# A change to a kernel

A Trainium2 kernel in Tile for eight cores. Each change is traced through the code before it is run; then its result is given, and at the end why.

## The inputs

From the reference program:

~~~python
kernel_name = 'mk_flamingo_gated_d1_seqx_r4_356c52'
~~~

The reference program's inputs, by name, type and shape, before any split over the cores:

~~~text
x: bfloat16 [32, 128, 512]
ctx_2048: bfloat16 [32, 128, 512]
g_xattn: bfloat16 [1]
g_ffn: bfloat16 [1]
L0_xattn_q_w: bfloat16 [512, 512]
L0_xattn_q_b: bfloat16 [512]
L0_xattn_k_w: bfloat16 [512, 512]
L0_xattn_k_b: bfloat16 [512]
L0_xattn_v_w: bfloat16 [512, 512]
L0_xattn_v_b: bfloat16 [512]
L0_xattn_k_img_w: bfloat16 [512, 512]
L0_xattn_k_img_b: bfloat16 [512]
L0_xattn_v_img_w: bfloat16 [512, 512]
L0_xattn_v_img_b: bfloat16 [512]
L0_xattn_o_w: bfloat16 [512, 512]
L0_xattn_o_b: bfloat16 [512]
L0_xattn_norm_q_w: bfloat16 [512]
L0_xattn_norm_k_w: bfloat16 [512]
L0_xattn_norm_k_img_w: bfloat16 [512]
L0_ffn_W_fc: bfloat16 [2048, 512]
L0_ffn_W_proj: bfloat16 [512, 2048]
~~~

## The kernel

This version passes the check below.

~~~python
from contextlib import ExitStack
import numpy as np
import concourse.tile as tile
from concourse import mybir
from concourse.libnrt import PhysicalAddress, get_dma_mask_from_physical, logical_to_physical_core_id
from concourse.masks import make_identity
F32 = mybir.dt.float32
BF16 = mybir.dt.bfloat16
U16 = mybir.dt.uint16
ALU = mybir.AluOpType
ACTF = mybir.ActivationFunctionType
AX = mybir.AxisListType
ALL = ("core_a", "core_b", "hbm")
P = 128
NB = 4
D = 512
HID = 2048
ET_ = mybir.EngineType
EPS32 = float(np.finfo(np.float32).eps)
SCALE = 1.0 / float(np.sqrt(32.0))
def input_shard_spec():
    return {
        "x": (ALL, None, None),
        "ctx_2048": (ALL, None, None),
        "L0_ffn_W_fc": (ALL, None),
        "L0_ffn_W_proj": (None, ALL),
    }
ORDER = """
ab1:D as1 sg1:D km1:x xst0 km0:s xst1 sgs1 tg1 xrs0:A xn0 xtp0 xrs1:G tg ksq1 xT0:D ksq0 xn1:D wqk qm0:s xtp1
mask1 kr0:A kn0 kr1:A kn1 xT1:D vm0:s ktp1 vc0 qsq0 ktp0 qr0:A qn0:A qtp0 kT1:A xst2 kT0:A qm1:x qT0:A xst3
qsq1 obt S0 qr1:A val1:G xrs2:A res1 M00 vm2:x ab2:D M01 M02 qn1:A M03 km3:x vc2 mtp0 neg0:D qtp1 xrs3:G ST0
ksq3 as2 qT1:A kr3:A E02 tpw1 km2:x xn2:G E03 E00 E01 xtp2 mine1:A res0 kn3 S1 ksq2 L0 rLa0 mask2 xT2:D M12
M11 rLb0 U0 send1 qm2:x M10 M13 vm1:s kr2:A aT0 mtp1 sg2:D xn3:G vc1 op0 neg1:D kn2 qsq2 ST1 xtp3 qr2:A x10
xT3:D qn2:A ktp2 qtp2 kT2:D qT2:D res2 E11 E10 E12 ktp3 qm3:x sgs2 E13 st0 S2 kT3:A M22 qsq3 val2:G rs0:G M23
M21 L1 qr3:A M20 rLa1 qn3:A U1 tpw2 rLb1 vm3:s qtp3 vc3 mtp2 yn0:G neg2:D qT3:A ytp0 aT1 ST2 yT0:D mine2:A E22
op1 E20 F01:s x11 E23 E21 R01 send2 F02:x res3 st1 S3 M33 M31 rs1:A L2 U2 M32 M30 F00:x R02 F03:s rLa2 rLb2
yn1:G aT2 H02 H01 R03 mtp3 ytp1 op2 yT1:A neg3:D x12 ST3 E30 G02:G E31 E33 E32 F10:x H03 F12:s R00 st2 R12 H00
R10 G03:G G00:D G01:D F11:x F13:s rs2:A R13 L3 R11 fs0:x H10 H12 rLa3 fb0 yn2:D rLb3 U3 G12:G H13 aT3 y00:s
sp0 ytp2 op3 H11 yT2:A ra0 x13 F21:x st3 R21 F20:s y01:x rs3:G H21 G13:G yn3 G21:D r20 G11:D ytp3 o00 G10:G
yT3:D R20 o01 F23:s R23 F33:x fs1:x e01 R33 F32:s F31:s fb1 R32 R31 sp1 H33 F30:x G33:D F22:s H23 H32 H31
y11:x ra1 G23:G r21 y10:x H20 G31:D G20:D R30 R22 H22 G32:G H30 G22:G G30:G fs3:x fs2:x y20:s o11 fb2 sp2 o10
fb3 sp3 ra2 r22 e11 o20 y21:x y30:s o21 e20 e21 ra3 r23 o30 y31:x e30 o31 e31
"""
def kernel(tc, ins, outs):
    nc = tc.nc
    out = outs[0]
    x, ctx = ins["x"], ins["ctx_2048"]
    with (
        tc.sbuf_pool(name="const", bufs=1) as cp,
        tc.sbuf_pool(name="work", bufs=2) as wp,
        tc.psum_pool(name="ps", bufs=1) as pp,
        tc.manual_schedule(engines={ET_.PE, ET_.DVE, ET_.Activation, ET_.Pool}),
    ):
        def psum(tag, shape, name, dt=F32):
            return pp.tile(shape, dt, name=name, tag=tag or "x", bufs=4)
        ctx2 = ctx.rearrange("b t d -> (b t) d")
        xv = x.rearrange("b t d -> t b d")
        ctxT = [cp.tile([P, 4, 256], BF16, name=f"ctxT{h}") for h in range(2)]
        wT = {nm: cp.tile([P, 4, 512], BF16, name="wT_" + nm) for nm in "kqvo"}
        x_sb = [cp.tile([P, 2, D], BF16, name=f"x_sb{h}") for h in range(2)]
        wf = cp.tile([P, 2, 8, 64], BF16, name="wf")
        wpj = cp.tile([P, 4, 4, 64], BF16, name="wpj")
        bias = {nm: cp.tile([P, D], BF16, name="bias_" + nm) for nm in "vo"}
        b_row = {nm: cp.tile([P, D], BF16, name="b_row_" + nm) for nm in "kq"}
        for nm in "kq":
            nc.vector.memset(b_row[nm][:], 0.0)
        nw = {nm: cp.tile([P, D], BF16, name="norm_" + nm) for nm in "kq"}
        full = {"k": "k_img", "q": "q", "v": "v_img", "o": "o"}
        def load_weight(k):
            nc.sync.dma_start_transpose(out=wT[k][:], in_=ins[f"L0_xattn_{full[k]}_w"][:, :])
        def load_row(dst, src):
            nc.sync.dma_start(out=dst[:], in_=src[None, :].to_broadcast((P, D)))
        def load_bias(k):
            load_row(bias[k], ins[f"L0_xattn_{full[k]}_b"])
        def load_ctx(h):
            nc.sync.dma_start_transpose(out=ctxT[h][:], in_=ctx2[256 * h : 256 * h + 256, :])
        def load_x(h):
            nc.sync.dma_start(out=x_sb[h][:], in_=xv[:, 2 * h : 2 * h + 2, :])
        load_ctx(0)
        nc.sync.dma_start(out=wf[:], in_=ins["L0_ffn_W_fc"].rearrange("(j p) (g e) -> p j g e", p=P, e=64))
        load_weight("k")
        nc.sync.dma_start(out=b_row["k"][0:1, :], in_=ins["L0_xattn_k_img_b"][None, :])
        load_x(0)
        load_weight("q")
        nc.sync.dma_start(out=b_row["q"][0:1, :], in_=ins["L0_xattn_q_b"][None, :])
        load_row(nw["k"], ins["L0_xattn_norm_k_img_w"])
        load_row(nw["q"], ins["L0_xattn_norm_q_w"])
        load_weight("v")
        load_bias("v")
        load_ctx(1)
        load_x(1)
        load_weight("o")
        load_bias("o")
        nc.sync.dma_start(out=wpj[:], in_=ins["L0_ffn_W_proj"].rearrange("(c p) (g e) -> p c g e", p=P, e=64))
        nc.scalar.preload_act_table_set("natural_log_exp_and_others")
        ident = cp.tile([P, P], BF16, name="ident")
        make_identity(nc, ident[:])
        g_sb = cp.tile([P, 2], BF16, name="g_sb")
        nc.gpsimd.dma_start(out=g_sb[:, 0:1], in_=ins["g_xattn"][None, :].to_broadcast((P, 1)))
        nc.gpsimd.dma_start(out=g_sb[:, 1:2], in_=ins["g_ffn"][None, :].to_broadcast((P, 1)))
        ones = cp.tile([P, P], BF16, name="ones")
        nc.vector.memset(ones[:], 1.0)
        inv32 = cp.tile([P, 1], F32, name="inv32")
        nc.vector.memset(inv32[:], 1.0 / 32.0)
        mhalf = cp.tile([P, 1], F32, name="mhalf")
        nc.vector.memset(mhalf[:], -0.5)
        eps_t = {v: cp.tile([P, 1], F32, name=f"eps{k}") for k, v in enumerate((1e-5, 1e-6, EPS32))}
        for v, t in eps_t.items():
            nc.vector.memset(t[:], v)
        Ms = []
        for b in range(NB):
            m = cp.tile([P, 4, P], BF16, name=f"M{b}")
            nc.vector.memset(m[:], 0.0)
            Ms.append(m)
        wps = psum("s", [P, 4, P], "warm")
        for k in range(9):
            nc.tensor.matmul(wps[:], lhsT=Ms[0][:, 0, :], rhs=Ms[0][:], start=True, stop=True)
        wqk_bc = cp.tile([P, D], BF16, name="wqk_bc")
        tg = cp.tile([P, 2], F32, name="tg")
        obias = cp.tile([P, D], F32, name="obias")
        x1 = [cp.tile([P, D], F32, name=f"x1_{b}") for b in range(NB)]
        xnT = [cp.tile([P, 4, P], BF16, name=f"xnT{b}") for b in range(NB)]
        kT = [cp.tile([P, 4, P], BF16, name=f"kT{b}") for b in range(NB)]
        qT = [cp.tile([P, 4, P], BF16, name=f"qT{b}") for b in range(NB)]
        V = [cp.tile([P, D], BF16, name=f"V{b}") for b in range(NB)]
        xn2T = [cp.tile([P, 4, P], BF16, name=f"xn2T{b}") for b in range(NB)]
        o_sb = [cp.tile([P, D], BF16, name=f"o_sb{b}") for b in range(NB)]
        mine1 = cp.tile([P, 2, 4, P], BF16, name="mine1")
        mine2 = cp.tile([P, 2, 4, P], BF16, name="mine2")
        every1 = cp.tile([P, 8, 1024], BF16, name="every1")
        every2 = cp.tile([P, 8, 1024], BF16, name="every2")
        W1 = every1[:].rearrange("p r (j c h) -> p r j c h", j=2, c=4)
        W2 = every2[:].rearrange("p r (j d) -> p r j d", j=2)
        def rstd_of(e, dst, src, eps, scale=1.0):
            if e == "G":
                nc.gpsimd.tensor_scalar(out=dst, in0=src, scalar1=scale, scalar2=eps, op0=ALU.mult, op1=ALU.add)
                nc.gpsimd.tensor_tensor(out=dst, in0=dst, in1=mhalf[:], op=ALU.pow)
            else:
                nc.scalar.activation(out=dst, in_=src, func=ACTF.Ln, bias=eps_t[eps][:], scale=scale)
                nc.scalar.activation(out=dst, in_=dst, func=ACTF.Exp, scale=-0.5)
        def small(name, w=1):
            return wp.tile([P, w], F32, name=name, tag=name, bufs=4)
        def copy(e, dst, src):
            if e == "A":
                nc.scalar.activation(out=dst, in_=src, func=ACTF.Copy)
            else:
                nc.vector.tensor_copy(out=dst, in_=src)
        ENG = {None: nc.vector, "D": nc.vector, "G": nc.gpsimd}
        xs = [x_sb[b // 2][:, b % 2, :] for b in range(NB)]
        steps = ORDER.split()
        T = {}
        ops = {}
        def op(f):
            ops[f.__name__] = f
            return f
        def transposed(src, t, name):
            tp = psum(t, [P, 4, P], name, BF16)
            for dk in range(4):
                nc.tensor.transpose(tp[:, dk, :], src[:, dk * P : (dk + 1) * P], ident[:])
            return tp
        def layernorm_stats(src, k):
            st = small("st", 6)
            nc.vector.bn_stats(out=st[:], in_=src)
            T[k] = small("mv", 2)
            nc.vector.bn_aggr(out=T[k][:], in_=st[:])
        def layernorm_rstd(e, k, kr):
            T[kr] = small("rs")
            rstd_of(e, T[kr][:], T[k][:, 1:2], 1e-5)
        def layernorm_apply(e, src, k, kr, kn):
            T[kn] = wp.tile([P, D], BF16, name="xn", tag="xn", bufs=3)
            ENG[e].tensor_scalar(out=T[kn][:], in0=src, scalar1=T[k][:, 0:1], scalar2=T[kr][:], op0=ALU.subtract, op1=ALU.mult)
        @op
        def wqk(b, q, e, t):
            nc.gpsimd.tensor_tensor(out=wqk_bc[:], in0=nw["k"][:], in1=nw["q"][:], op=ALU.mult)
        @op
        def tga(b, q, e, t):
            nc.scalar.activation(out=tg[:], in_=g_sb[:], func=ACTF.Exp, scale=2.0)
        @op
        def tgd(b, q, e, t):
            nc.vector.tensor_scalar(out=tg[:], in0=tg[:], scalar1=1.0, scalar2=None, op0=ALU.add)
            nc.vector.reciprocal(out=tg[:], in_=tg[:])
            nc.vector.tensor_scalar(out=tg[:], in0=tg[:], scalar1=-2.0, scalar2=1.0, op0=ALU.mult, op1=ALU.add)
        @op
        def obt(b, q, e, t):
            nc.vector.tensor_scalar(out=obias[:], in0=bias["o"][:], scalar1=tg[:, 0:1], scalar2=None, op0=ALU.mult)
        @op
        def res(b, q, e, t):
            nc.gpsimd.tensor_tensor(out=x1[b][:], in0=xs[b], in1=obias[:], op=ALU.add)
        wsh = {1: wf, 2: wpj}
        mine = {1: mine1, 2: mine2}
        def bc(t):
            return t[:].unsqueeze(2).to_broadcast((P, 16, 64))
        def w3(k):
            return wsh[k][:].rearrange("p a g e -> p (a g) e")
        def w_part(e, k, nm, func, keep, put):
            T[nm, k] = wp.tile([P, 16, 64], BF16, name=nm, tag=nm, bufs=2)
            if e == "D":
                src, dst = w3(k).bitcast(U16), T[nm, k][:].bitcast(U16)
                nc.vector.tensor_scalar(out=dst, in0=src, scalar1=keep, scalar2=put, op0=ALU.bitwise_and, op1=ALU.bitwise_or)
            else:
                nc.scalar.activation(out=T[nm, k][:], in_=w3(k), func=func)
        @op
        def ab(k, q, e, t):
            w_part(e, k, "ab", ACTF.Abs, 0x7FFF, 0)
        @op
        def sg(k, q, e, t):
            w_part(e, k, "sg", ACTF.Sign, 0x8000, 0x3F80)
        @op
        def wscale(k, q, e, t):
            asum = small("asum", 16)
            nc.vector.tensor_reduce(out=asum[:], in_=w3(k), axis=AX.X, op=ALU.add, apply_absolute_value=True)
            T["sc", k] = wp.tile([P, 16], BF16, name="sc", tag="sc", bufs=2)
            nc.vector.tensor_scalar(out=T["sc", k][:], in0=asum[:], scalar1=1.0 / 64.0, scalar2=1e-8, op0=ALU.mult, op1=ALU.max)
            T["th", k] = small("th", 16)
            nc.vector.tensor_scalar(out=T["th", k][:], in0=T["sc", k][:], scalar1=0.501953125, scalar2=None, op0=ALU.mult)
        @op
        def mask(k, q, e, t):
            ENG[e].tensor_tensor(out=T["ab", k][:], in0=T["ab", k][:], in1=bc(T["th", k]), op=ALU.is_gt)
        @op
        def sgs(k, q, e, t):
            nc.gpsimd.tensor_tensor(out=T["sg", k][:], in0=T["sg", k][:], in1=bc(T["sc", k]), op=ALU.mult)
        @op
        def val(k, q, e, t):
            ENG[e].tensor_tensor(out=T["ab", k][:], in0=T["ab", k][:], in1=T["sg", k][:], op=ALU.mult)
        @op
        def tpw(k, q, e, t):
            qv = T["ab", k][:].rearrange("p (j g) e -> p j (g e)", j=4 if k == 2 else 2)
            T["tpw", k] = psum(t, [P, 2, 4, P], "tpw", BF16)
            for j in range(2):
                for c in range(4):
                    src = qv[:, c, j * P : (j + 1) * P] if k == 2 else qv[:, j, c * P : (c + 1) * P]
                    nc.tensor.transpose(T["tpw", k][:, j, c, :], src, ident[:])
        @op
        def minew(k, q, e, t):
            copy(e, mine[k][:], T["tpw", k][:])
        @op
        def send(k, q, e, t):
            every = every1 if k == 1 else every2
            if k == 1:
                shared = [every1, every2, *rcv.values()]
                T["cc"] = outer.enter_context(tc.collective(replica_groups=[list(range(8))], shared_outs=[t[:] for t in shared], sems=2 + len(pieces)))
                T["sem"] = dict(zip(pieces, T["cc"].sems[2:]))
            cc = T["cc"]
            cc.remote_dma_broadcast_einops(every[:], mine[k][:].rearrange("p j c h -> p (j c h)"), remote_sem=cc.sems[k - 1], repeat="R p f -> S p R f")
            cc.wait_inc(cc.sems[k - 1], 16, acquire=[every[:]])
        @op
        def xst(b, q, e, t):
            layernorm_stats(xs[b], ("xmv", b))
        @op
        def xrs(b, q, e, t):
            layernorm_rstd(e, ("xmv", b), ("xrs", b))
        @op
        def xn(b, q, e, t):
            layernorm_apply(e, xs[b], ("xmv", b), ("xrs", b), ("xn", b))
        @op
        def xtp(b, q, e, t):
            T["xtp", b] = transposed(T["xn", b], t, "xtp")
        @op
        def xT(b, q, e, t):
            copy(e, xnT[b][:], T["xtp", b][:])
        def proj(k, src, b, t):
            T[k + "m", b] = ps = psum(t, [P, 512], k + "m")
            on_pe = f"{k}c{b}" not in steps
            if on_pe:
                nc.tensor.matmul(ps[:], lhsT=ones[:], rhs=b_row[k][:], start=True, stop=False)
            for dk in range(4):
                nc.tensor.matmul(ps[:], lhsT=src[:, dk, :], rhs=wT[k][:, dk, :], start=dk == 0 and not on_pe, stop=dk == 3)
            T[k, b] = ps
        def ctx_of(b):
            return ctxT[b // 2][:, :, (b % 2) * P : (b % 2 + 1) * P]
        @op
        def km(b, q, e, t):
            proj("k", ctx_of(b), b, t)
        @op
        def qm(b, q, e, t):
            proj("q", xnT[b], b, t)
        def add_bias(k, b):
            T[k, b] = wp.tile([P, D], BF16, name=k + "c", tag="kqc", bufs=4)
            nc.vector.tensor_tensor(out=T[k, b][:], in0=T[k + "m", b][:], in1=bias[k][:], op=ALU.add)
        @op
        def kc(b, q, e, t):
            add_bias("k", b)
        @op
        def qc(b, q, e, t):
            add_bias("q", b)
        def sumsq(k, b):
            sq = wp.tile([P, D], BF16, name="sq", tag="sq", bufs=2)
            T["ss" + k, b] = small("ssq")
            nc.scalar.activation(out=sq[:], in_=T[k, b][:], func=ACTF.Square, accum_out=T["ss" + k, b][:])
        @op
        def ksq(b, q, e, t):
            sumsq("k", b)
        @op
        def qsq(b, q, e, t):
            sumsq("q", b)
        @op
        def kr(b, q, e, t):
            rstd_of(e, T["ssk", b][:], T["ssk", b][:], 1e-6, 1.0 / D)
        @op
        def qr(b, q, e, t):
            rstd_of(e, T["ssq", b][:], T["ssq", b][:], 1e-6, 1.0 / D)
        @op
        def kw(b, q, e, t):
            T["kw", b] = wp.tile([P, D], BF16, name="kw", tag="kw", bufs=2)
            nc.gpsimd.tensor_tensor(out=T["kw", b][:], in0=T["k", b][:], in1=wqk_bc[:], op=ALU.mult)
        def normed(e, k, b, src):
            dst = T[k + "n", b] = wp.tile([P, D], BF16, name="kqn", tag="kqn", bufs=4)
            if e == "A":
                nc.scalar.activation(out=dst[:], in_=src[:], func=ACTF.Copy, scale=T["ss" + k, b][:])
            else:
                nc.vector.tensor_scalar(out=dst[:], in0=src[:], scalar1=T["ss" + k, b][:], scalar2=None, op0=ALU.mult)
        @op
        def kn(b, q, e, t):
            if ("kw", b) in T:
                normed(e, "k", b, T["kw", b])
            else:
                T["kn", b] = wp.tile([P, D], BF16, name="kqn", tag="kqn", bufs=4)
                nc.vector.scalar_tensor_tensor(out=T["kn", b][:], in0=T["k", b][:], scalar=T["ssk", b][:], in1=wqk_bc[:], op0=ALU.mult, op1=ALU.mult)
        @op
        def qn(b, q, e, t):
            normed(e, "q", b, T["q", b])
        @op
        def ktp(b, q, e, t):
            T["ktp", b] = transposed(T["kn", b], t, "ktp")
        @op
        def qtp(b, q, e, t):
            T["qtp", b] = transposed(T["qn", b], t, "qtp")
        @op
        def kTo(b, q, e, t):
            copy(e, kT[b][:], T["ktp", b][:])
        @op
        def qTo(b, q, e, t):
            copy(e, qT[b][:], T["qtp", b][:])
        @op
        def vm(b, q, e, t):
            T["vm", b] = psum(t, [P, 512], "vm")
            for dk in range(4):
                nc.tensor.matmul(T["vm", b][:], lhsT=ctx_of(b)[:, dk, :], rhs=wT["v"][:, dk, :], start=dk == 0, stop=dk == 3)
        @op
        def vc(b, q, e, t):
            nc.vector.tensor_tensor(out=V[b][:], in0=T["vm", b][:], in1=bias["v"][:], op=ALU.add)
        @op
        def S(b, q, e, t):
            T["S", b] = [psum("s", [P, 4, P], "S") for _ in range(4)]
            for ob in range(4):
                for i in range(4):
                    r = slice(32 * i, 32 * i + 32)
                    nc.tensor.matmul(T["S", b][i][:, ob, :], lhsT=qT[b][r, ob, :], rhs=kT[b][r, ob, :], start=True, stop=True, tile_position=(32 * i, 0))
        @op
        def M(b, i, e, t):
            nc.vector.tensor_reduce(out=Ms[b][:, :, 32 * i : 32 * i + 1], in_=T["S", b][i][:], axis=AX.X, op=ALU.max, negate=True)
        @op
        def mtp(b, q, e, t):
            T["mtp", b] = psum(t, [P, 4, P], "mtp", BF16)
            for ob in range(4):
                nc.tensor.transpose(T["mtp", b][:, ob, :], Ms[b][:, ob, :], ident[:])
        @op
        def neg(b, q, e, t):
            T["neg", b] = wp.tile([P, 4, P], BF16, name="negm", tag="negm", bufs=2)
            copy(e, T["neg", b][:], T["mtp", b][:])
        @op
        def ST(b, q, e, t):
            T["E", b] = wp.tile([P, 4, 4, P], BF16, name="E", tag="E", bufs=2)
            T["ST", b] = sts = [psum("s", [P, 4, P], "ST") for _ in range(4)]
            for i in range(4):
                nc.tensor.matmul(sts[i][:], lhsT=ones[32 * i : 32 * i + 1, :], rhs=T["neg", b][32 * i : 32 * i + 1, :, :], start=True, stop=False, tile_position=(32 * i, 0), skip_group_check=True)
            for ob in range(4):
                for i in range(4):
                    r = slice(32 * i, 32 * i + 32)
                    nc.tensor.matmul(sts[i][:, ob, :], lhsT=kT[b][r, ob, :], rhs=qT[b][r, ob, :], start=False, stop=True, tile_position=(32 * i, 0), skip_group_check=True)
        @op
        def E(b, i, e, t):
            nc.scalar.activation(out=T["E", b][:, i], in_=T["ST", b][i][:], func=ACTF.Exp, scale=SCALE)
        @op
        def L(b, q, e, t):
            T["L", b] = psum(t, [P, 4, P], "L")
            for i in range(4):
                nc.tensor.matmul(T["L", b][32 * i : 32 * i + 32, :, :], lhsT=ones[:, 0:32], rhs=T["E", b][:, i], start=True, stop=True, tile_position=(0, 32 * i))
        @op
        def U(b, q, e, t):
            T["U", b] = psum(t, [P, 4, P], "U")
            for ob in range(4):
                for i in range(4):
                    hd = ob * 4 + i
                    nc.tensor.matmul(T["U", b][32 * i : 32 * i + 32, ob, :], lhsT=V[b][:, 32 * hd : 32 * hd + 32], rhs=T["E", b][:, i, ob, :], start=True, stop=True, tile_position=(0, 32 * i))
        @op
        def rLa(b, q, e, t):
            T["rL", b] = wp.tile([P, 4, P], F32, name="rL", tag="rL", bufs=2)
            nc.scalar.activation(out=T["rL", b][:], in_=T["L", b][:], func=ACTF.Ln)
        @op
        def rLb(b, q, e, t):
            nc.scalar.activation(out=T["rL", b][:], in_=T["rL", b][:], func=ACTF.Exp, scale=-1.0)
        @op
        def aT(b, q, e, t):
            T["aT", b] = wp.tile([P, 4, P], BF16, name="aT", tag="aT", bufs=2)
            nc.vector.tensor_tensor(out=T["aT", b][:], in0=T["U", b][:], in1=T["rL", b][:], op=ALU.mult)
        @op
        def opj(b, q, e, t):
            T["op", b] = psum(t, [P, 512], "op")
            for ob in range(4):
                nc.tensor.matmul(T["op", b][:], lhsT=T["aT", b][:, ob, :], rhs=wT["o"][:, ob, :], start=ob == 0, stop=ob == 3)
        @op
        def x1o(b, q, e, t):
            nc.vector.scalar_tensor_tensor(out=x1[b][:], in0=T["op", b][:], scalar=tg[:, 0:1], in1=x1[b][:], op0=ALU.mult, op1=ALU.add)
        @op
        def st(b, q, e, t):
            layernorm_stats(x1[b][:], ("mv", b))
        @op
        def rs(b, q, e, t):
            layernorm_rstd(e, ("mv", b), ("rs", b))
        @op
        def yn(b, q, e, t):
            layernorm_apply(e, x1[b][:], ("mv", b), ("rs", b), ("yn", b))
        @op
        def ytp(b, q, e, t):
            T["ytp", b] = transposed(T["yn", b], t, "ytp")
        @op
        def yT(b, q, e, t):
            copy(e, xn2T[b][:], T["ytp", b][:])
        @op
        def F(b, q, e, t):
            if ("h", b) not in T:
                T["h", b] = wp.tile([P, 16, P], BF16, name="h", tag="h", bufs=4)
                T["h2", b] = wp.tile([P, 16, P], BF16, name="h2", tag="h2", bufs=3)
            T["F", b, q] = psum(t, [P, 4, P], "F")
            for k in range(4):
                kk = 4 * q + k
                for dk in range(4):
                    nc.tensor.matmul(T["F", b, q][:, k, :], lhsT=W1[:, kk // 2, kk % 2, dk, :], rhs=xn2T[b][:, dk, :], start=dk == 0, stop=dk == 3)
        @op
        def R(b, q, e, t):
            T["R", b, q] = wp.tile([P, 4, P], BF16, name="hr", tag="hr", bufs=3)
            nc.scalar.activation(out=T["R", b, q][:], in_=T["F", b, q][:], func=ACTF.Relu)
        @op
        def H(b, q, e, t):
            nc.vector.tensor_tensor(out=T["h", b][:, 4 * q : 4 * q + 4, :], in0=T["R", b, q][:], in1=T["R", b, q][:], op=ALU.mult)
        @op
        def G(b, q, e, t):
            h = T["h", b][:, 4 * q : 4 * q + 4, :]
            ENG[e].tensor_tensor(out=T["h2", b][:, 4 * q : 4 * q + 4, :], in0=h, in1=h, op=ALU.mult)
        @op
        def fs(b, q, e, t):
            T["fs", b] = psum(t, [P, P], "fs")
            for k in range(16):
                g = k % 4
                nc.tensor.matmul(T["fs", b][32 * g : 32 * g + 32, :], lhsT=ones[:, 0:32], rhs=T["h2", b][:, k, :], start=k < 4, stop=k >= 12, tile_position=(0, 32 * g))
        @op
        def fb(b, q, e, t):
            T["fb", b] = wp.tile([P, P], F32, name="fb", tag="fb", bufs=2)
            nc.vector.tensor_copy(out=T["fb", b][:], in_=T["fs", b][:])
        @op
        def sp(b, q, e, t):
            T["sp", b] = psum(t, [P, 1], "sp")
            nc.tensor.matmul(T["sp", b][:], lhsT=T["fb", b][:], rhs=inv32[:], start=True, stop=True)
        @op
        def ra(b, q, e, t):
            T["r2", b] = small("r2")
            rstd_of("A", T["r2", b][:], T["sp", b][:], EPS32, 1.0 / HID)
        @op
        def r2(b, q, e, t):
            nc.vector.tensor_tensor(out=T["r2", b][:], in0=T["r2", b][:], in1=tg[:, 1:2], op=ALU.mult)
        @op
        def y(b, c, e, t):
            T["y", b, c] = psum(t, [P, 256], "y")
            for kk in range(16):
                nc.tensor.matmul(T["y", b, c][:], lhsT=T["h", b][:, kk, :], rhs=W2[:, kk // 2, kk % 2, 256 * c : 256 * c + 256], start=kk == 0, stop=kk == 15)
        @op
        def o(b, c, e, t):
            sl = slice(256 * c, 256 * c + 256)
            nc.vector.scalar_tensor_tensor(out=o_sb[b][:, sl], in0=T["y", b, c][:], scalar=T["r2", b][:], in1=x1[b][:, sl], op0=ALU.mult, op1=ALU.add)
        pieces = {(0, 1): (0, D), (1, 1): (0, D), (2, 0): (0, 256), (2, 1): (256, 512), (3, 0): (0, 256), (3, 1): (256, 512)}
        rcv = {k: cp.tile([P, 7, hi - lo], BF16, name=f"rcv{k[0]}{k[1]}") for k, (lo, hi) in pieces.items()}
        outv = out.rearrange("(r b) t d -> t r b d", r=8)
        @op
        def emit(b, c, e, t):
            lo, hi = pieces[b, c]
            cc, sm, dst = T["cc"], T["sem"][b, c], rcv[b, c]
            (nc.scalar if b == 3 else nc.sync).dma_start(out=outv[:, 0, b, lo:hi], in_=o_sb[b][:, lo:hi])
            for arm in tc.SwitchCoreId([ET_.Pool, ET_.SP], n=128):
                rank = arm.logical % 8
                phys = [logical_to_physical_core_id(arm.logical - rank + r, arm.node_id_4, trn_type="TRN2") for r in range(8)]
                assert phys[rank] == arm.pa.phys
                masks = [get_dma_mask_from_physical(phys[r], phys[0]) for r in range(8)]
                if rank:
                    pa = PhysicalAddress.from_phys(phys[0], node_id=arm.node_id_4)
                    cc.remote_dma(dst[:, rank - 1, :], o_sb[b][:, lo:hi], remote_sem=sm, pid=pa.pnc, routing_id=pa.rid, dma_engine_mask=masks[rank])
                else:
                    if "entered" not in T or T["entered"] == (b, c):
                        T["entered"] = (b, c)
                        cc.wait_entry_barrier(synchronizes=[r[:] for r in rcv.values()])
                    cc.wait_inc(sm, sum(bin(m).count("1") for m in masks[1:]), acquire=[dst[:]])
                    nc.sync.dma_start(out=outv[:, 1:8, b, lo:hi], in_=dst[:])
        alias = {"as": "wscale", "mine": "minew", "kT": "kTo", "qT": "qTo", "op": "opj", "x1": "x1o", "e": "emit"}
        whole = {"wqk": "wqk", "tg1": "tga", "tg": "tgd", "obt": "obt"}
        outer = ExitStack()
        for step in steps:
            nm, *opt = step.split(":")
            eng = next((v for v in opt if v in "DAG"), None)
            tag = next((v for v in opt if v in ("x", "s")), None)
            if nm in whole:
                ops[whole[nm]](0, 0, eng, tag)
                continue
            base = max((k for k in [*ops, *alias] if nm.startswith(k) and nm[len(k) :].isdigit()), key=len)
            idx = [int(v) for v in nm[len(base) :]]
            ops[alias.get(base, base)](idx[0], idx[1] if len(idx) > 1 else 0, eng, tag)
        outer.close()
~~~

## The check

Each version is built for the chip and then run in the instruction-level simulator with its race detector on. The run must end, and the outputs must be finite and agree with the reference within bounds. A version can fail by a data race, a semaphore race, a deadlock, NaN or inf, wrong values, a read of memory that it has not written, or a refusal by the build. The simulator fills memory that was never written with NaN and refuses most reads of bytes that still belong to an earlier tile. Tile gives a tile its slot at its first write; tiles of one tag take their slots in the order in which the code first writes them, while other ready work may be reordered; a deadlock over slots is found when the kernel is built.

## Change 1, to the kernel above

~~~diff
--- before.py
+++ after.py
@@ -17,6 +17,7 @@
 HID = 2048
 ET_ = mybir.EngineType
 EPS32 = float(np.finfo(np.float32).eps)
+LAST_PARTS = 2
 SCALE = 1.0 / float(np.sqrt(32.0))
 def input_shard_spec():
     return {
@@ -26,20 +27,21 @@
         "L0_ffn_W_proj": (None, ALL),
     }
 ORDER = """
-ab1:D as1 sg1:D km1:x xst0 km0:s xst1 sgs1 tg1 xrs0:A xn0 xtp0 xrs1:G tg ksq1 xT0:D ksq0 xn1:D wqk qm0:s xtp1
-mask1 kr0:A kn0 kr1:A kn1 xT1:D vm0:s ktp1 vc0 qsq0 ktp0 qr0:A qn0:A qtp0 kT1:A xst2 kT0:A qm1:x qT0:A xst3
-qsq1 obt S0 qr1:A val1:G xrs2:A res1 M00 vm2:x ab2:D M01 M02 qn1:A M03 km3:x vc2 mtp0 neg0:D qtp1 xrs3:G ST0
-ksq3 as2 qT1:A kr3:A E02 tpw1 km2:x xn2:G E03 E00 E01 xtp2 mine1:A res0 kn3 S1 ksq2 L0 rLa0 mask2 xT2:D M12
-M11 rLb0 U0 send1 qm2:x M10 M13 vm1:s kr2:A aT0 mtp1 sg2:D xn3:G vc1 op0 neg1:D kn2 qsq2 ST1 xtp3 qr2:A x10
-xT3:D qn2:A ktp2 qtp2 kT2:D qT2:D res2 E11 E10 E12 ktp3 qm3:x sgs2 E13 st0 S2 kT3:A M22 qsq3 val2:G rs0:G M23
-M21 L1 qr3:A M20 rLa1 qn3:A U1 tpw2 rLb1 vm3:s qtp3 vc3 mtp2 yn0:G neg2:D qT3:A ytp0 aT1 ST2 yT0:D mine2:A E22
-op1 E20 F01:s x11 E23 E21 R01 send2 F02:x res3 st1 S3 M33 M31 rs1:A L2 U2 M32 M30 F00:x R02 F03:s rLa2 rLb2
-yn1:G aT2 H02 H01 R03 mtp3 ytp1 op2 yT1:A neg3:D x12 ST3 E30 G02:G E31 E33 E32 F10:x H03 F12:s R00 st2 R12 H00
-R10 G03:G G00:D G01:D F11:x F13:s rs2:A R13 L3 R11 fs0:x H10 H12 rLa3 fb0 yn2:D rLb3 U3 G12:G H13 aT3 y00:s
-sp0 ytp2 op3 H11 yT2:A ra0 x13 F21:x st3 R21 F20:s y01:x rs3:G H21 G13:G yn3 G21:D r20 G11:D ytp3 o00 G10:G
-yT3:D R20 o01 F23:s R23 F33:x fs1:x e01 R33 F32:s F31:s fb1 R32 R31 sp1 H33 F30:x G33:D F22:s H23 H32 H31
-y11:x ra1 G23:G r21 y10:x H20 G31:D G20:D R30 R22 H22 G32:G H30 G22:G G30:G fs3:x fs2:x y20:s o11 fb2 sp2 o10
-fb3 sp3 ra2 r22 e11 o20 y21:x y30:s o21 e20 e21 ra3 r23 o30 y31:x e30 o31 e31
+xst1 xst0 xrs1:G xn1:D xrs0:A xn0 xtp0 xtp1 xst2 km0:s tg1 xrs2:G xst3 km1:x ab1:A tg xn2:D xT0:D xrs3:G sg1:A
+xT1:A xtp2 km2:x as1 kc1 mask1 ksq0 obt qm0:x xT2:A ksq1 qm2:s kr0:G wqk qsq0 qr0:A qm1:x qn0:A kn0 xn3:G qc2
+kr1:A ktp0 kc2 kT0:A qtp0 xtp3 qT0:D kw1 qsq1 ab2:D sg2:D xT3:A S0 M01 km3:x M00 qsq2 qr1:A qn1:A qr2:A kn1:A
+kw2 res3 M03 M02 ksq2 kc3 res0 sgs1 qm3:x qtp1 mtp0 neg0:D qT1:D as2 qc3 ktp1 kT1:A ST0 E01 E00 E03 mask2 E02
+S1 kr2:A ksq3 M13 L0 vm0:x M12 M11 res2 val1:G rLa0 M10 vm1:x kr3:G mtp1 qsq3 kn2:A qr3:A ktp2 qn3:A rLb0
+qn2:A vc0 U0 neg1:D ST1 vc1 res1 aT0 tpw1 mine1:D kT2:D E13 qtp2 sgs2 kw3 E10 E11 E12 op0 qT2:D send1 S2 x10
+M22 M21 L1 M20 M23 kn3:A vm2:x rLa1 vc2 val2:G vm3:x rLb1 mtp2 neg2:D U1 ktp3 ST2 st0 aT1 qtp3 kT3:A tpw2 vc3
+rs0:G op1 yn0:D ytp0 E20 E22 qT3:D x11 E21 E23 st1 S3 yT0:A L2 rs1:G M31 M32 U2 yn1:D rLa2 F02:x F00:s R02:A
+rLb2 M33 mine2:A M30 R00:A ytp1 yT1:D aT2 H00:G F01:x mtp3 neg3:A F10:x R01:A ST3 E31 E30 E33 E32 H02:D op2
+F13:s F03:x G00:D L3 x12 H01:D G01:D st2 U3 send2 rs2:G rLa3 G02:D F12:s F11:x R03:D rLb3 R10:A yn2:D R13:A
+H10:G H13:G H03:G G03:G aT3 ytp2 op3 R12:D yT2:D R11:A F23:x F21:s F20:x fs0:x H12:D x13 st3 rs3:A G12:G G10:D
+yn3 ytp3 R23:A fb0 G13:D H11:G H23:G G23:D yT3:A F22:x R22:A F30:x R21:A F31:s R31:A F33:s sp0 R30:D R33:A
+R20:D F32:x ra0 y00:s H21:D H30:D H31:D H22:G G30:G G31:D y01:s H33:D y10:x H20:D G21:G G33:D R32:A G11:G r20
+G22:D H32:D G20:D fs2:x fs1:x G32:D fs3:s o00 y20:s o01 e01 fb2 fb3 sp2 fb1 ra2 sp1 ra1 r22 sp3 y11:s o20
+y21:x r21 y30:s ra3 o10 e20 e10 o11 o21 r23 o30 y31:x e11 e21 e30 o31 e31
 """
 def kernel(tc, ins, outs):
     nc = tc.nc
@@ -60,7 +62,7 @@
         x_sb = [cp.tile([P, 2, D], BF16, name=f"x_sb{h}") for h in range(2)]
         wf = cp.tile([P, 2, 8, 64], BF16, name="wf")
         wpj = cp.tile([P, 4, 4, 64], BF16, name="wpj")
-        bias = {nm: cp.tile([P, D], BF16, name="bias_" + nm) for nm in "vo"}
+        bias = {nm: cp.tile([P, D], BF16, name="bias_" + nm) for nm in "kvoq"}
         b_row = {nm: cp.tile([P, D], BF16, name="b_row_" + nm) for nm in "kq"}
         for nm in "kq":
             nc.vector.memset(b_row[nm][:], 0.0)
@@ -76,25 +78,27 @@
             nc.sync.dma_start_transpose(out=ctxT[h][:], in_=ctx2[256 * h : 256 * h + 256, :])
         def load_x(h):
             nc.sync.dma_start(out=x_sb[h][:], in_=xv[:, 2 * h : 2 * h + 2, :])
+        load_x(0)
+        load_weight("k")
+        load_x(1)
         load_ctx(0)
         nc.sync.dma_start(out=wf[:], in_=ins["L0_ffn_W_fc"].rearrange("(j p) (g e) -> p j g e", p=P, e=64))
-        load_weight("k")
-        nc.sync.dma_start(out=b_row["k"][0:1, :], in_=ins["L0_xattn_k_img_b"][None, :])
-        load_x(0)
+        load_ctx(1)
         load_weight("q")
-        nc.sync.dma_start(out=b_row["q"][0:1, :], in_=ins["L0_xattn_q_b"][None, :])
+        load_bias("k")
         load_row(nw["k"], ins["L0_xattn_norm_k_img_w"])
         load_row(nw["q"], ins["L0_xattn_norm_q_w"])
+        load_bias("v")
+        load_bias("o")
+        load_bias("q")
+        nc.sync.dma_start(out=wpj[:], in_=ins["L0_ffn_W_proj"].rearrange("(c p) (g e) -> p c g e", p=P, e=64))
+        load_weight("o")
         load_weight("v")
-        load_bias("v")
-        load_ctx(1)
-        load_x(1)
-        load_weight("o")
-        load_bias("o")
-        nc.sync.dma_start(out=wpj[:], in_=ins["L0_ffn_W_proj"].rearrange("(c p) (g e) -> p c g e", p=P, e=64))
         nc.scalar.preload_act_table_set("natural_log_exp_and_others")
+        nc.gpsimd.dma_start(out=b_row["k"][0:1, :], in_=ins["L0_xattn_k_img_b"][None, :])
         ident = cp.tile([P, P], BF16, name="ident")
         make_identity(nc, ident[:])
+        nc.gpsimd.dma_start(out=b_row["q"][0:1, :], in_=ins["L0_xattn_q_b"][None, :])
         g_sb = cp.tile([P, 2], BF16, name="g_sb")
         nc.gpsimd.dma_start(out=g_sb[:, 0:1], in_=ins["g_xattn"][None, :].to_broadcast((P, 1)))
         nc.gpsimd.dma_start(out=g_sb[:, 1:2], in_=ins["g_ffn"][None, :].to_broadcast((P, 1)))
@@ -123,7 +127,6 @@
         kT = [cp.tile([P, 4, P], BF16, name=f"kT{b}") for b in range(NB)]
         qT = [cp.tile([P, 4, P], BF16, name=f"qT{b}") for b in range(NB)]
         V = [cp.tile([P, D], BF16, name=f"V{b}") for b in range(NB)]
-        xn2T = [cp.tile([P, 4, P], BF16, name=f"xn2T{b}") for b in range(NB)]
         o_sb = [cp.tile([P, D], BF16, name=f"o_sb{b}") for b in range(NB)]
         mine1 = cp.tile([P, 2, 4, P], BF16, name="mine1")
         mine2 = cp.tile([P, 2, 4, P], BF16, name="mine2")
@@ -238,8 +241,8 @@
             every = every1 if k == 1 else every2
             if k == 1:
                 shared = [every1, every2, *rcv.values()]
-                T["cc"] = outer.enter_context(tc.collective(replica_groups=[list(range(8))], shared_outs=[t[:] for t in shared], sems=2 + len(pieces)))
-                T["sem"] = dict(zip(pieces, T["cc"].sems[2:]))
+                T["cc"] = outer.enter_context(tc.collective(replica_groups=[list(range(8))], shared_outs=[t[:] for t in shared], sems=2 + len(lanes)))
+                T["sem"] = dict(zip(lanes, T["cc"].sems[2:]))
             cc = T["cc"]
             cc.remote_dma_broadcast_einops(every[:], mine[k][:].rearrange("p j c h -> p (j c h)"), remote_sem=cc.sems[k - 1], repeat="R p f -> S p R f")
             cc.wait_inc(cc.sems[k - 1], 16, acquire=[every[:]])
@@ -275,7 +278,7 @@
         def qm(b, q, e, t):
             proj("q", xnT[b], b, t)
         def add_bias(k, b):
-            T[k, b] = wp.tile([P, D], BF16, name=k + "c", tag="kqc", bufs=4)
+            T[k, b] = wp.tile([P, D], BF16, name=k + "c", tag="kqc", bufs=5)
             nc.vector.tensor_tensor(out=T[k, b][:], in0=T[k + "m", b][:], in1=bias[k][:], op=ALU.add)
         @op
         def kc(b, q, e, t):
@@ -301,7 +304,7 @@
             rstd_of(e, T["ssq", b][:], T["ssq", b][:], 1e-6, 1.0 / D)
         @op
         def kw(b, q, e, t):
-            T["kw", b] = wp.tile([P, D], BF16, name="kw", tag="kw", bufs=2)
+            T["kw", b] = wp.tile([P, D], BF16, name="kw", tag="kqc", bufs=5)
             nc.gpsimd.tensor_tensor(out=T["kw", b][:], in0=T["k", b][:], in1=wqk_bc[:], op=ALU.mult)
         def normed(e, k, b, src):
             dst = T[k + "n", b] = wp.tile([P, D], BF16, name="kqn", tag="kqn", bufs=4)
@@ -416,7 +419,7 @@
             T["ytp", b] = transposed(T["yn", b], t, "ytp")
         @op
         def yT(b, q, e, t):
-            copy(e, xn2T[b][:], T["ytp", b][:])
+            copy(e, xnT[b][:], T["ytp", b][:])
         @op
         def F(b, q, e, t):
             if ("h", b) not in T:
@@ -426,14 +429,17 @@
             for k in range(4):
                 kk = 4 * q + k
                 for dk in range(4):
-                    nc.tensor.matmul(T["F", b, q][:, k, :], lhsT=W1[:, kk // 2, kk % 2, dk, :], rhs=xn2T[b][:, dk, :], start=dk == 0, stop=dk == 3)
+                    nc.tensor.matmul(T["F", b, q][:, k, :], lhsT=W1[:, kk // 2, kk % 2, dk, :], rhs=xnT[b][:, dk, :], start=dk == 0, stop=dk == 3)
         @op
         def R(b, q, e, t):
             T["R", b, q] = wp.tile([P, 4, P], BF16, name="hr", tag="hr", bufs=3)
-            nc.scalar.activation(out=T["R", b, q][:], in_=T["F", b, q][:], func=ACTF.Relu)
+            if e == "D":
+                nc.vector.tensor_scalar(out=T["R", b, q][:], in0=T["F", b, q][:], scalar1=0.0, scalar2=None, op0=ALU.max)
+            else:
+                nc.scalar.activation(out=T["R", b, q][:], in_=T["F", b, q][:], func=ACTF.Relu)
         @op
         def H(b, q, e, t):
-            nc.vector.tensor_tensor(out=T["h", b][:, 4 * q : 4 * q + 4, :], in0=T["R", b, q][:], in1=T["R", b, q][:], op=ALU.mult)
+            ENG[e].tensor_tensor(out=T["h", b][:, 4 * q : 4 * q + 4, :], in0=T["R", b, q][:], in1=T["R", b, q][:], op=ALU.mult)
         @op
         def G(b, q, e, t):
             h = T["h", b][:, 4 * q : 4 * q + 4, :]
@@ -468,28 +474,33 @@
         def o(b, c, e, t):
             sl = slice(256 * c, 256 * c + 256)
             nc.vector.scalar_tensor_tensor(out=o_sb[b][:, sl], in0=T["y", b, c][:], scalar=T["r2", b][:], in1=x1[b][:, sl], op0=ALU.mult, op1=ALU.add)
-        pieces = {(0, 1): (0, D), (1, 1): (0, D), (2, 0): (0, 256), (2, 1): (256, 512), (3, 0): (0, 256), (3, 1): (256, 512)}
+        pieces = {(b, c): (256 * c if b else 0, 256 * c + 256) for b in range(NB) for c in range(2) if b or c}
         rcv = {k: cp.tile([P, 7, hi - lo], BF16, name=f"rcv{k[0]}{k[1]}") for k, (lo, hi) in pieces.items()}
         outv = out.rearrange("(r b) t d -> t r b d", r=8)
+        last = tuple(int(v) for v in steps[-1][1:3])
+        parts = {k: [slice(P * i // n, P * (i + 1) // n) for i in range(n)] for k in pieces for n in [LAST_PARTS if k == last else 1]}
+        lanes = [(k, i) for k in pieces for i in range(len(parts[k]))]
         @op
         def emit(b, c, e, t):
             lo, hi = pieces[b, c]
-            cc, sm, dst = T["cc"], T["sem"][b, c], rcv[b, c]
-            (nc.scalar if b == 3 else nc.sync).dma_start(out=outv[:, 0, b, lo:hi], in_=o_sb[b][:, lo:hi])
+            cc, dst = T["cc"], rcv[b, c]
+            own = nc.gpsimd if (b, c) == last else nc.sync
+            own.dma_start(out=outv[:, 0, b, lo:hi], in_=o_sb[b][:, lo:hi])
             for arm in tc.SwitchCoreId([ET_.Pool, ET_.SP], n=128):
                 rank = arm.logical % 8
                 phys = [logical_to_physical_core_id(arm.logical - rank + r, arm.node_id_4, trn_type="TRN2") for r in range(8)]
                 assert phys[rank] == arm.pa.phys
                 masks = [get_dma_mask_from_physical(phys[r], phys[0]) for r in range(8)]
-                if rank:
-                    pa = PhysicalAddress.from_phys(phys[0], node_id=arm.node_id_4)
-                    cc.remote_dma(dst[:, rank - 1, :], o_sb[b][:, lo:hi], remote_sem=sm, pid=pa.pnc, routing_id=pa.rid, dma_engine_mask=masks[rank])
-                else:
-                    if "entered" not in T or T["entered"] == (b, c):
-                        T["entered"] = (b, c)
-                        cc.wait_entry_barrier(synchronizes=[r[:] for r in rcv.values()])
-                    cc.wait_inc(sm, sum(bin(m).count("1") for m in masks[1:]), acquire=[dst[:]])
-                    nc.sync.dma_start(out=outv[:, 1:8, b, lo:hi], in_=dst[:])
+                if rank == 0 and T.setdefault("entered", (b, c)) == (b, c):
+                    cc.wait_entry_barrier(synchronizes=[r[:] for r in rcv.values()])
+                for i, rows in enumerate(parts[b, c]):
+                    sm = T["sem"][(b, c), i]
+                    if rank:
+                        pa = PhysicalAddress.from_phys(phys[0], node_id=arm.node_id_4)
+                        cc.remote_dma(dst[rows, rank - 1, :], o_sb[b][rows, lo:hi], remote_sem=sm, pid=pa.pnc, routing_id=pa.rid, dma_engine_mask=masks[rank])
+                    else:
+                        cc.wait_inc(sm, sum(bin(m).count("1") for m in masks[1:]), acquire=[dst[rows]])
+                        nc.sync.dma_start(out=outv[rows, 1:8, b, lo:hi], in_=dst[rows])
         alias = {"as": "wscale", "mine": "minew", "kT": "kTo", "qT": "qTo", "op": "opj", "x1": "x1o", "e": "emit"}
         whole = {"wqk": "wqk", "tg1": "tga", "tg": "tgd", "obt": "obt"}
         outer = ExitStack()
~~~

### Trace

1. The hunks in order.
 - `LAST_PARTS = 2` is added, and ORDER is replaced whole: all four scheduled engines get a new instruction order, with `:D` on some R steps and `:G` on some H steps.
 - `bias` gains k and q. The load order changes, and the `b_row` DMAs move to the gpsimd queue.
 - `xn2T` is removed; yT writes and F reads `xnT`.
 - `send` sizes its semaphores by `lanes`.
 - Tag `kqc` goes from 4 to 5 slots and now also holds `kw`.
 - R may run on VectorE and H on GpSimd. The tag `hr` keeps `bufs=3`.
 - `pieces` becomes seven entries, and the last one is split in two row halves. `emit` loops over the parts.

2. Space. `bias` adds 2 x 1 KiB, `kqc` adds 1 KiB, the old `kw` tag gives back 2 KiB and `xn2T` gives back 4 KiB. `rcv` holds 512 + 6 x 256 = 2048 columns against 512 + 512 + 4 x 256 = 2048 before. The net is 3 KiB less per partition.

3. Does yT overwrite `xnT` while qm still needs it? qm0 to qm3 all stand in ORDER ahead of yT0, and yT1 to yT3 come later still. F reads after its own yT: F02 follows yT0:A, F10 also uses b=0... correction, F10 is b=1, and it follows yT1:D. The tracked write-after-read dependency covers the rest.

4. New operands. R with `:D` is `tensor_scalar` max 0.0 from one PSUM input to an SBUF bf16 output, which the Trainium skill's PSUM page permits for VectorE. H with `:G` reads and writes SBUF only, so GpSimd never sees PSUM. `sg1:A` uses Sign, which gives 0 at zero where the bit form gives +1; the mask is 0 there, because |0| is not above a positive threshold, so the value is unchanged.

5. Bias paths. Steps kc1, kc2, kc3, qc2, qc3 exist, so those projections skip the `b_row` matmul and add `bias["k"]` or `bias["q"]`, both loaded. km0, qm0, qm1 start with the `b_row` matmul; its rows are memset first and row 0 is then loaded. kw exists for 1, 2 and 3; kn0 takes the fused form from PSUM.

6. `kqc`, 5 slots. First writes: kc1, qc2, kc2, kw1, kw2, kc3, qc3, kw3. Before kc3 the readers ksq1, kw1 (of kc1), kn1 (of kw1) and ksq2, kw2 (of kc2) have all been issued, so three slots come free without anything later. kc3 and qc3 take two and kw3 the third, although qc2 stays live until qn2. With slots drawn from a pool of free ones, this closes.

7. PSUM tags "x" and "s", 4 banks each, 8 in all. Tight spots on "x":
 - U2: tpw2 and L2 live, op1 and ytp0 already read by x11 and yT0, so a bank is free.
 - L3: F10, op2, F03 live, L3 makes four; U3 needs op2's bank, read by x12 just before.
 - F11: rLa3 has freed L3.
 - ytp3: F23, F20, fs0 live, it is the fourth after x13.

 On "s", F00 arrives after M31 and M32, and ST3 after M33, M30 and R00. These close.

8. emit. `pieces` has (0,1), (1,0), (1,1), (2,0), (2,1), (3,0), (3,1), and ORDER holds e01, e20, e10, e11, e21, e30, e31. The last is (3,1), with rows 0:64 and 64:128, so `lanes` has 8 entries and `sems=2 + 8`. Each lane has its own semaphore, and the wait counts the mask bits of ranks 1 to 7, one `remote_dma` each. `setdefault` makes only e01 run the entry barrier. Piece (0,1) spans 0:512 and follows o00 and o01. This holds.

9. Tag `hr`, 3 slots, each released by the H that reads it. First trips: R02, R00, R01, with H00:G standing before R01, so three at most. Middle: R03, R10, R13 are three; H10, H13, H03 on Pool release them before R12:D. Then R12, R11, with H12:D following, then R23, with H11:G and H23:G after it. All fit.

10. Late trips: ORDER reads `R22:A F30:x R21:A F31:s R31:A F33:s sp0 R30:D R33:A R20:D F32:x ra0 y00:s H21:D H30:D H31:D H22:G`. Six R tiles are first written before any of their H steps. R22, R21, R31 take the three slots. Does a release on another engine rescue this, as it can when R is on ScalarE and H on VectorE?
 - R30:D waits for one slot. H22:G is on Pool, which does not stand behind VectorE's R30, so R22's slot can go to R30.
 - R33:A then needs a slot. The holders are R21, R31, R30; their readers are H21:D, H31:D, H30:D.
 - R20:D needs a further slot and must come after R33 in the tag's order. On VectorE it stands ahead of H21, H30, H31.

11. Can VectorE run H21 before R20? `tc.manual_schedule(engines={ET_.PE, ET_.DVE, ET_.Activation, ET_.Pool})` names VectorE, so its written order is taken as kept; the definition of that call is not printed. In the old ORDER all R steps ran on ScalarE and all H on VectorE, so oversubscription such as R12, R10, R13, R11 was released by H10 on the other queue. Here R20 waits for a slot that only H21, H30 or H31 can release, and all three stand behind R20 on the same queue. The cycle is R20 → slot → H21 → R20, with R33 stuck on the same slot. Timing does not alter it.

12. Tag `h2` (3 slots) reuses b=0's after fs0, which precedes b=3's first G. `kqn` releases through ktp and qtp ahead of need.

13. Weighing: accesses, values and semaphores in the changed lines hold. The slot cycle on `hr` is present on every schedule that keeps VectorE's written order, and it would be found when the kernel is built. The forecast is a deadlock; the remaining doubt is how strictly the manual schedule holds.

Verdict before the run: it deadlocks (chance of passing: 10 in 100).

### Result

The version deadlocked.

~~~text
concourse.bass_interp.DeadlockException: Deadlock detected!
Tile hr_1289 (needed by I-1290, InstActivation from kernel.py::439) is waiting for a slot of tag 'hr' (without tag= or offset=, a tile's tag is its name) of pool 'work' (bufs=3); all of that tag's slots are held by hr_1247, hr_1266, hr_1287.
If the tiles on a line above must be live at the same time, raise bufs= for their tag or give some of them another tag.
Core 0, ins I-1292, InstTensorScalarPtr from kernel.py::437 deadlocked waiting for instruction I-1290, InstActivation from kernel.py::439 to start in instruction I-1292
Core 0, ins I-1311, InstActivation from kernel.py::142 deadlocked waiting for instruction I-1290, InstActivation from kernel.py::439 to start in instruction I-1311
Core 0, ins I-1312, InstActivation from kernel.py::143 deadlocked waiting for instruction I-1311, InstActivation from kernel.py::142 to complete in instruction I-1312
Core 0, ins I-1330, InstTensorTensor from kernel.py::442 deadlocked waiting for instruction I-1292, InstTensorScalarPtr from kernel.py::437 to start in instruction I-1330
Core 0, ins I-1331, InstTensorTensor from kernel.py::442 deadlocked waiting for instruction I-1330, InstTensorTensor from kernel.py::442 to start in instruction I-1331
Core 0, ins I-1332, InstTensorTensor from kernel.py::442 deadlocked waiting for instruction I-1331, InstTensorTensor from kernel.py::442 to start in instruction I-1332
Core 0, ins I-1334, InstTensorTensor from kernel.py::446 deadlocked waiting for instruction I-1331, InstTensorTensor from kernel.py::442 to complete in instruction I-1334
Core 0, ins I-1335, InstTensorTensor from kernel.py::446 deadlocked waiting for instruction I-1332, InstTensorTensor from kernel.py::442 to complete in instruction I-1335
Core 0, ins I-1353, InstTensorTensor from kernel.py::442 deadlocked waiting for instruction I-1290, InstActivation from kernel.py::439 to complete in instruction I-1353
Core 0, ins I-1353, InstTensorTensor from kernels/tile_
~~~

## Trying a fix

Steps 10 and 11 hold. The waiting `hr_1289` is R33:A, whose activation is I-1290; the holders `hr_1247`, `hr_1266`, `hr_1287` are R21, R31, R30 by write order. I-1292 is R20:D, and I-1330 to I-1332 are H21, H30, H31 behind it. Six tiles precede those readers, so `hr` needs more slots.

~~~diff
--- before.py
+++ after.py
@@ -433,5 +433,5 @@
         @op
         def R(b, q, e, t):
-            T["R", b, q] = wp.tile([P, 4, P], BF16, name="hr", tag="hr", bufs=3)
+            T["R", b, q] = wp.tile([P, 4, P], BF16, name="hr", tag="hr", bufs=6)
             if e == "D":
                 nc.vector.tensor_scalar(out=T["R", b, q][:], in0=T["F", b, q][:], scalar1=0.0, scalar2=None, op0=ALU.max)
~~~

R22, R21, R31, R30, R33 and R20 can all be live, so R20:D reaches its slot and VectorE goes on to H21, H30, H31. Three more slots of 1 KiB use exactly the 3 KiB that the change saved. Later bursts count out: `fb1` needs only sp2 on the PE, and both PSUM tags stay within four live tiles. What remains is an unseen fault in the split emit, which this stall came before. Chance of passing: 88 in 100.

The patched version was refused by the build.

~~~text
ValueError: Not enough space for pool "work" with 74.1875 kb per partition, max_allocated=0 in MemoryType.SB. There was 72.125 kb per partition left
Pool allocated at kernel.py:52
~~~

### A second try, on top of the first

The first cause stands, but its patch fell short: the build stopped at space. It reports 74.1875 kb for pool `work` against 72.125 left. Each `hr` slot is 1 KiB, so 3 slots need 71.1875, 4 need 72.1875 and 5 need 73.1875; even four are refused. Step 2 miscounted: the old ORDER has no kc, qc or kw step, so tags `kqc` and `kw` held nothing there, and five `kqc` slots are 5 KiB new. The repair must therefore work with three slots. On VectorE, R20:D stands ahead of H21, H30 and H31, the readers that release slots; placing it after them breaks the cycle. R30 takes the slot of R22 once H22 on Pool has read it, R33 that of R21 after H21, and R20 one released by H30 or H31.

~~~diff
--- before.py
+++ after.py
@@ -40,5 +40,5 @@
 H10:G H13:G H03:G G03:G aT3 ytp2 op3 R12:D yT2:D R11:A F23:x F21:s F20:x fs0:x H12:D x13 st3 rs3:A G12:G G10:D
 yn3 ytp3 R23:A fb0 G13:D H11:G H23:G G23:D yT3:A F22:x R22:A F30:x R21:A F31:s R31:A F33:s sp0 R30:D R33:A
-R20:D F32:x ra0 y00:s H21:D H30:D H31:D H22:G G30:G G31:D y01:s H33:D y10:x H20:D G21:G G33:D R32:A G11:G r20
+F32:x ra0 y00:s H21:D H30:D H31:D R20:D H22:G G30:G G31:D y01:s H33:D y10:x H20:D G21:G G33:D R32:A G11:G r20
 G22:D H32:D G20:D fs2:x fs1:x G32:D fs3:s o00 y20:s o01 e01 fb2 fb3 sp2 fb1 ra2 sp1 ra1 r22 sp3 y11:s o20
 y21:x r21 y30:s ra3 o10 e20 e10 o11 o21 r23 o30 y31:x e11 e21 e30 o31 e31
@@ -433,5 +433,5 @@
         @op
         def R(b, q, e, t):
-            T["R", b, q] = wp.tile([P, 4, P], BF16, name="hr", tag="hr", bufs=6)
+            T["R", b, q] = wp.tile([P, 4, P], BF16, name="hr", tag="hr", bufs=3)
             if e == "D":
                 nc.vector.tensor_scalar(out=T["R", b, q][:], in0=T["F", b, q][:], scalar1=0.0, scalar2=None, op0=ALU.max)
~~~

Space returns to 71.1875 kb of 72.125. R20 now keeps the bank of F20 longer, but at F32 tag `x` holds F20, F30, sp0 and F32, which is four, and y10 follows R20. R32:A comes after H33 and H20, so `hr` never again needs more than three. No engine waits on something behind its own wait. The split emit remains unseen by a run and is the main doubt. Chance of passing: 88 in 100.

The patched version passed the check.

The run confirms that three `hr` slots suffice in the new order; the first try's "so `hr` needs more slots" was false. So was its "exactly the 3 KiB that the change saved": the change adds 3 KiB. The split emit passed too; nothing was run on a chip. The second try's "must therefore work with three slots" was too strong: room could also have been freed in another tag. The patch removes the slot cycle itself. It gives up only R20's place ahead of H21, H30 and H31. `R20:A` might also serve, untested.

## Why change 1 failed

A tile waits for a free slot of its tag, tiles of one tag are first written in code order, and a scheduled engine keeps its written order. The first two come from the check's text and the message, the third from the blocked chain. A writer must therefore not stand ahead of the only readers that can free its slot on their own queue. In the original ORDER every R ran on ScalarE and every H on VectorE, so an R without a slot never stood ahead of its releasing H on one queue.

The space refusal has its own rule: a tag of the pool `work` takes room only if some step of ORDER allocates from it. The changed lines take 2 KiB less outside the pool `work` and 5 KiB more inside it.

On a chip. The build stops while the instructions are being ordered, so no program exists and nothing reaches a chip.

The trace in hindsight. The forecast was right, and steps 10 and 11 decided it. Step 11 rested on `manual_schedule`, whose definition is not printed; the result settles that doubt, since the H steps wait for R20 to start. The message also shows R20 held by the tag order that step 10 states, while R33 is the one refused a slot.

Step 2 was wrong: its "3 KiB less per partition" counted `kqc` and `kw` as in use before the change. The true net is 3 KiB more, and the first patch failed on it. The patched version passed, so the check found no second fault in accesses, values or semaphores behind the deadlock.

To carry over. When a change moves or reorders the writers or the releasing readers of a slot-limited tag, above all where both now share a queue, count the tag's first writes in the new order against `bufs`. Look for a writer waiting, directly or through tag order, ahead of the only readers that can free a slot. Before raising `bufs`, recount the space from the tags that the steps really allocate; moving the writer may need none.
